# DLRM tower: split float32r Gram products, smaller one-hot groups, id-row slots in rotation, and on-chip buffers that share space

A Trainium2 kernel in raw Bass, reviewed for correctness before it was run.

## The reference

~~~python
import numpy as np
import jax
import jax.numpy as jnp
def _softmax(x, axis=-1):
    return jax.nn.softmax(x, axis=axis)
def _gelu(x):
    return jax.nn.gelu(x, approximate=True)
def _silu(x):
    return jax.nn.silu(x)
def _sigmoid(x):
    return jax.nn.sigmoid(x)
def _layernorm(x, axis=-1, eps=1e-05):
    m = jnp.mean(x, axis=axis, keepdims=True)
    v = jnp.var(x, axis=axis, keepdims=True)
    return (x - m) / jnp.sqrt(v + eps)
def _scatter_add(tgt, idx, src, axis=0):
    return tgt.at[idx].add(src)
def _segment_sum(src, seg, n):
    return jax.ops.segment_sum(src, seg, n)
kernel_name = 'mk_dlrm_tower_d1_rec_r8_786a94'
def setup_inputs(seed: int=0):
    np.random.seed(seed)
    _w = jnp.asarray
    def _rec_inputs():
        import jax
        import jax.numpy as jnp
        _tk = jax.random.key(seed)
        dense_ctx = jax.random.normal(jax.random.fold_in(_tk, 190), (2048, 16), jnp.float32)
        ids = jnp.stack([jax.random.randint(jax.random.fold_in(_tk, 200 + f), (2048,), 0, v, jnp.int32) for f, v in enumerate([12500, 12500, 125000, 12500, 1000, 1250, 1250, 12500, 1250, 12500, 1250, 1250, 12500, 1000, 1250, 12500, 1250, 12500, 1000, 1000, 1250, 1000, 1000, 1000, 1250, 1250, 1250])], axis=1)
        tbl_0 = 0.05 * jax.random.normal(jax.random.fold_in(_tk, 500 + 0), (12500, 128), jnp.float32)
        tbl_1 = 0.05 * jax.random.normal(jax.random.fold_in(_tk, 500 + 1), (12500, 128), jnp.float32)
        tbl_2 = 0.05 * jax.random.normal(jax.random.fold_in(_tk, 500 + 2), (125000, 128), jnp.float32)
        tbl_3 = 0.05 * jax.random.normal(jax.random.fold_in(_tk, 500 + 3), (12500, 128), jnp.float32)
        tbl_4 = 0.05 * jax.random.normal(jax.random.fold_in(_tk, 500 + 4), (1000, 128), jnp.float32)
        tbl_5 = 0.05 * jax.random.normal(jax.random.fold_in(_tk, 500 + 5), (1250, 128), jnp.float32)
        tbl_6 = 0.05 * jax.random.normal(jax.random.fold_in(_tk, 500 + 6), (1250, 128), jnp.float32)
        tbl_7 = 0.05 * jax.random.normal(jax.random.fold_in(_tk, 500 + 7), (12500, 128), jnp.float32)
        tbl_8 = 0.05 * jax.random.normal(jax.random.fold_in(_tk, 500 + 8), (1250, 128), jnp.float32)
        tbl_9 = 0.05 * jax.random.normal(jax.random.fold_in(_tk, 500 + 9), (12500, 128), jnp.float32)
        tbl_10 = 0.05 * jax.random.normal(jax.random.fold_in(_tk, 500 + 10), (1250, 128), jnp.float32)
        tbl_11 = 0.05 * jax.random.normal(jax.random.fold_in(_tk, 500 + 11), (1250, 128), jnp.float32)
        tbl_12 = 0.05 * jax.random.normal(jax.random.fold_in(_tk, 500 + 12), (12500, 128), jnp.float32)
        tbl_13 = 0.05 * jax.random.normal(jax.random.fold_in(_tk, 500 + 13), (1000, 128), jnp.float32)
        tbl_14 = 0.05 * jax.random.normal(jax.random.fold_in(_tk, 500 + 14), (1250, 128), jnp.float32)
        tbl_15 = 0.05 * jax.random.normal(jax.random.fold_in(_tk, 500 + 15), (12500, 128), jnp.float32)
        tbl_16 = 0.05 * jax.random.normal(jax.random.fold_in(_tk, 500 + 16), (1250, 128), jnp.float32)
        tbl_17 = 0.05 * jax.random.normal(jax.random.fold_in(_tk, 500 + 17), (12500, 128), jnp.float32)
        tbl_18 = 0.05 * jax.random.normal(jax.random.fold_in(_tk, 500 + 18), (1000, 128), jnp.float32)
        tbl_19 = 0.05 * jax.random.normal(jax.random.fold_in(_tk, 500 + 19), (1000, 128), jnp.float32)
        tbl_20 = 0.05 * jax.random.normal(jax.random.fold_in(_tk, 500 + 20), (1250, 128), jnp.float32)
        tbl_21 = 0.05 * jax.random.normal(jax.random.fold_in(_tk, 500 + 21), (1000, 128), jnp.float32)
        tbl_22 = 0.05 * jax.random.normal(jax.random.fold_in(_tk, 500 + 22), (1000, 128), jnp.float32)
        tbl_23 = 0.05 * jax.random.normal(jax.random.fold_in(_tk, 500 + 23), (1000, 128), jnp.float32)
        tbl_24 = 0.05 * jax.random.normal(jax.random.fold_in(_tk, 500 + 24), (1250, 128), jnp.float32)
        tbl_25 = 0.05 * jax.random.normal(jax.random.fold_in(_tk, 500 + 25), (1250, 128), jnp.float32)
        tbl_26 = 0.05 * jax.random.normal(jax.random.fold_in(_tk, 500 + 26), (1250, 128), jnp.float32)
        _rk = jax.random.fold_in(_tk, 7)
        W_top1 = 0.0521996 * jax.random.normal(jax.random.fold_in(_tk, 801), (367, 512), jnp.float32)
        W_top2 = 0.0441942 * jax.random.normal(jax.random.fold_in(_tk, 802), (512, 256), jnp.float32)
        W_top3 = 0.0625 * jax.random.normal(jax.random.fold_in(_tk, 803), (256, 1), jnp.float32)
        b_top1 = jnp.zeros((512,), jnp.float32)
        b_top2 = jnp.zeros((256,), jnp.float32)
        return (dense_ctx, ids, tbl_0, tbl_1, tbl_2, tbl_3, tbl_4, tbl_5, tbl_6, tbl_7, tbl_8, tbl_9, tbl_10, tbl_11, tbl_12, tbl_13, tbl_14, tbl_15, tbl_16, tbl_17, tbl_18, tbl_19, tbl_20, tbl_21, tbl_22, tbl_23, tbl_24, tbl_25, tbl_26, W_top1, b_top1, W_top2, b_top2, W_top3)
    dense_ctx, ids, tbl_0, tbl_1, tbl_2, tbl_3, tbl_4, tbl_5, tbl_6, tbl_7, tbl_8, tbl_9, tbl_10, tbl_11, tbl_12, tbl_13, tbl_14, tbl_15, tbl_16, tbl_17, tbl_18, tbl_19, tbl_20, tbl_21, tbl_22, tbl_23, tbl_24, tbl_25, tbl_26, W_top1, b_top1, W_top2, b_top2, W_top3 = _rec_inputs()
    def _L0_rec_setup():
        import jax, jax.numpy as jnp
        import numpy as np
        def _tri_indices(num_feas):
            return np.array([i * num_feas + j for j in range(1, num_feas) for i in range(j)], dtype=np.int32)
        key = jax.random.key(seed)
        batch, num_feas, embed_dim = (2048, 27, 128)
        inputs = jax.random.normal(key, (batch, num_feas, embed_dim), dtype=jnp.float32)
        return {'inputs': inputs, 'num_feas': num_feas}
    _L0_rec_all = _L0_rec_setup()
    _L0_rec_in = {k: v for k, v in _L0_rec_all.items() if k in ()}
    del _L0_rec_all
    return {'dense_ctx': dense_ctx, 'ids': ids, 'tbl_0': tbl_0, 'tbl_1': tbl_1, 'tbl_2': tbl_2, 'tbl_3': tbl_3, 'tbl_4': tbl_4, 'tbl_5': tbl_5, 'tbl_6': tbl_6, 'tbl_7': tbl_7, 'tbl_8': tbl_8, 'tbl_9': tbl_9, 'tbl_10': tbl_10, 'tbl_11': tbl_11, 'tbl_12': tbl_12, 'tbl_13': tbl_13, 'tbl_14': tbl_14, 'tbl_15': tbl_15, 'tbl_16': tbl_16, 'tbl_17': tbl_17, 'tbl_18': tbl_18, 'tbl_19': tbl_19, 'tbl_20': tbl_20, 'tbl_21': tbl_21, 'tbl_22': tbl_22, 'tbl_23': tbl_23, 'tbl_24': tbl_24, 'tbl_25': tbl_25, 'tbl_26': tbl_26, 'W_top1': W_top1, 'b_top1': b_top1, 'W_top2': W_top2, 'b_top2': b_top2, 'W_top3': W_top3}
def reference(dense_ctx, ids, tbl_0, tbl_1, tbl_2, tbl_3, tbl_4, tbl_5, tbl_6, tbl_7, tbl_8, tbl_9, tbl_10, tbl_11, tbl_12, tbl_13, tbl_14, tbl_15, tbl_16, tbl_17, tbl_18, tbl_19, tbl_20, tbl_21, tbl_22, tbl_23, tbl_24, tbl_25, tbl_26, W_top1, b_top1, W_top2, b_top2, W_top3):
    import jax
    import jax.numpy as jnp
    def _L0_rec_ref(inputs, num_feas):
        import jax, jax.numpy as jnp
        import numpy as np
        def _tri_indices(num_feas):
            return np.array([i * num_feas + j for j in range(1, num_feas) for i in range(j)], dtype=np.int32)
        dot = jnp.einsum('bnd,bmd->bnm', inputs, inputs)
        idx = jnp.asarray(_tri_indices(num_feas))
        flat = dot.reshape(inputs.shape[0], num_feas * num_feas)
        return flat[:, idx]
    e = jnp.stack([tbl_0[ids[:, 0]], tbl_1[ids[:, 1]], tbl_2[ids[:, 2]], tbl_3[ids[:, 3]], tbl_4[ids[:, 4]], tbl_5[ids[:, 5]], tbl_6[ids[:, 6]], tbl_7[ids[:, 7]], tbl_8[ids[:, 8]], tbl_9[ids[:, 9]], tbl_10[ids[:, 10]], tbl_11[ids[:, 11]], tbl_12[ids[:, 12]], tbl_13[ids[:, 13]], tbl_14[ids[:, 14]], tbl_15[ids[:, 15]], tbl_16[ids[:, 16]], tbl_17[ids[:, 17]], tbl_18[ids[:, 18]], tbl_19[ids[:, 19]], tbl_20[ids[:, 20]], tbl_21[ids[:, 21]], tbl_22[ids[:, 22]], tbl_23[ids[:, 23]], tbl_24[ids[:, 24]], tbl_25[ids[:, 25]], tbl_26[ids[:, 26]]], axis=1)
    z = _L0_rec_ref(e, 27)
    z = z.reshape(z.shape[0], -1)
    h = jnp.concatenate([z, dense_ctx], axis=1)
    h = jnp.maximum(h @ W_top1 + b_top1, 0.0)
    h = jnp.maximum(h @ W_top2 + b_top2, 0.0)
    y = h @ W_top3
    return y
_drawn_inputs = setup_inputs
def setup_inputs(seed=0):
    import zlib
    import numpy as np
    out = dict(_drawn_inputs(seed))
    spreads = {'b_top1': (0.0, 0.1), 'b_top2': (0.0, 0.1)}
    factors = {}
    for name, (base, spread) in spreads.items():
        noise = np.random.default_rng([zlib.crc32(name.encode()), seed]).standard_normal(out[name].shape)
        drawn = base * np.exp(spread * noise) if base else spread * noise
        out[name] = jnp.asarray(drawn.astype(out[name].dtype))
    for name, factor in factors.items():
        out[name] = (out[name] * factor).astype(out[name].dtype)
    return out
~~~

## The kernel before

This version passed the check below.

~~~python
from contextlib import ExitStack
import concourse.bass as bass
from concourse import mybir
P = 128
F32 = mybir.dt.float32
F32R = mybir.dt.float32r
I32 = mybir.dt.int32
ONE_HOT = (4, 13, 18, 19, 20, 21, 22, 23, 24)
ROWS_PER_CHUNK = 125
ALU = mybir.AluOpType
ACT = mybir.ActivationFunctionType
def dlrm_tower(nc, dense, ids, idsT, tables, w1, b1, w2, b2, w3, y):
    B, FEATS = ids.shape
    D = tables[0].shape[1]
    DENSE = dense.shape[1]
    H1, H2 = w2.shape
    FLAT = w1.shape[0]
    PAIRS = FEATS * (FEATS - 1) // 2
    assert D == P and FLAT == PAIRS + DENSE
    TILE = P
    TT = 4
    BLOCK = TILE * TT
    BLOCKS = B // BLOCK
    ROWS = 32
    J = P // ROWS
    G = BLOCK // J
    GT = TILE // J
    N = FEATS - 1
    PER_BANK = 4
    GATHERED = [f for f in range(FEATS) if f not in ONE_HOT]
    GF = len(GATHERED)
    QUADS = -(-GF // PER_BANK)
    HALF = BLOCK // 2
    HT = HALF // TILE
    O = len(ONE_HOT)
    R = ROWS_PER_CHUNK
    CHUNKS = [tables[f].shape[0] // R for f in ONE_HOT]
    MAXC = max(CHUNKS)
    GROUP = MAXC // 2
    SLOTS = 4
    GH = 2 * O
    O_FIRST = (O + 1) // 2
    STEPS = O + HT * QUADS
    STAGES = 4
    assert all(tables[f].shape[0] == R * c and c % 2 == 0 for f, c in zip(ONE_HOT, CHUNKS))
    assert 2 * GH % SLOTS == 0 and 2 * STEPS % 2 == 0
    UNIT = 2 * PER_BANK
    UNITS = GT // UNIT
    ZB = -(-N // PER_BANK)
    KC = -(-FLAT // P)
    C1 = H1 // P
    C2 = H2 // P
    def quad(q):
        return GATHERED[q * PER_BANK:(q + 1) * PER_BANK]
    assert all(quad(q)[-1] - quad(q)[0] == len(quad(q)) - 1 for q in range(QUADS))
    def group_chunks(o, i):
        return range(i * CHUNKS[o] // 2, (i + 1) * CHUNKS[o] // 2)
    def one_hot_step(o):
        return o if o < O_FIRST else o + QUADS
    def quad_step(t, q):
        return O_FIRST + q if t == 0 else O + QUADS + q
    ctx = ExitStack()
    with ctx:
        def sb(name, shape, dt=F32):
            return ctx.enter_context(nc.sbuf_tensor(name, shape, dt))
        def ps(name, shape):
            return ctx.enter_context(nc.psum_tensor(name, shape, F32))
        def sem(name):
            return ctx.enter_context(nc.semaphore(name))
        idx = sb("idx", [P, TT, FEATS], I32)
        emb = sb("emb", [P, 2, GF, D])
        tbl_parts = sb("tbl_parts", [R, 2, sum(CHUNKS), D], F32R)
        ids_rows = sb("ids_rows", [R, O, HALF], I32)
        one_hot = sb("one_hot", [R, SLOTS, GROUP, HALF], F32R)
        row_i = sb("row_i", [R, MAXC], I32)
        row_of = sb("row_of", [R, MAXC])
        embT = sb("embT", [P, 2, TILE, ROWS])
        gram = sb("gram", [P, N, G])
        flat = sb("flat", [P, J, FLAT])
        flatT = sb("flatT", [P, KC, BLOCK])
        h1T = sb("h1T", [P, C1, BLOCK])
        h2T = sb("h2T", [P, C2, BLOCK])
        y_sb = sb("y_sb", [1, BLOCK])
        w1_sb = sb("w1_sb", [P, KC, H1])
        w2_sb = sb("w2_sb", [P, C1, H2])
        w3_sb = sb("w3_sb", [P, C2])
        b1_sb = sb("b1_sb", [P, C1])
        b2_sb = sb("b2_sb", [P, C2])
        ident = sb("ident", [P, P])
        gram_flat = gram[0:R, :, :].rearrange("p n g -> p (n g)")
        stage = [gram_flat[:, 0:MAXC * D], gram_flat[:, MAXC * D:2 * MAXC * D],
                 h1T[0:R, :, :].rearrange("p c n -> p (c n)")[:, 0:MAXC * D],
                 flatT[0:R, :, :].rearrange("p c n -> p (c n)")[:, 0:MAXC * D]]
        part_at = [sum(CHUNKS[:o]) for o in range(O)]
        embT_ps = [ps(f"embT_ps{i}", [P, 512]) for i in range(2)]
        gram_ps = [ps(f"gram_ps{i}", [P, 2, 512]) for i in range(2)]
        late_ps = [ps(f"late_ps{i}", [P, 512]) for i in range(2)]
        ident_zeroed = sem("ident_zeroed")
        ident_ready = sem("ident_ready")
        pad_zeroed = sem("pad_zeroed")
        weights_loaded = sem("weights_loaded")
        idx_loaded = [sem(f"idx_loaded{t}") for t in range(TT)]
        gathered = [[sem(f"gathered{b}_{q}") for q in range(QUADS)] for b in range(2)]
        gather_allowed = sem("gather_allowed")
        turned = sem("turned")
        rows_numbered = sem("rows_numbered")
        row_of_ready = sem("row_of_ready")
        staged = [sem(f"staged{i}") for i in range(STAGES)]
        high_ready = sem("high_ready")
        low_ready = sem("low_ready")
        ids_loaded = [sem(f"ids_loaded{o}") for o in range(O)]
        one_hot_built = sem("one_hot_built")
        one_hot_used = sem("one_hot_used")
        embT_ready = sem("embT_ready")
        dotted = sem("dotted")
        gram_ready = sem("gram_ready")
        z_turned = sem("z_turned")
        flat_ready = sem("flat_ready")
        dense_loaded = sem("dense_loaded")
        flat_turned = sem("flat_turned")
        flatT_ready = sem("flatT_ready")
        h1_summed = sem("h1_summed")
        h1_ready = sem("h1_ready")
        h2_summed = sem("h2_summed")
        h2_ready = sem("h2_ready")
        y_summed = sem("y_summed")
        y_ready = sem("y_ready")
        y_stored = sem("y_stored")
        block = ctx.enter_context(nc.Block())
        def each_block(eng, body):
            body(0)
            with eng.Fori(1, BLOCKS) as s:
                body(s)
        def first(s):
            return isinstance(s, int) and s == 0
        @block.sync
        def _(sp):
            def load_idx(s, t):
                if not first(s):
                    sp.wait_ge(turned, QUADS * (TT * (s - 1) + t + 1))
                sp.dma_start(idx[:, t, :], ids[bass.ds(s * BLOCK + t * TILE, TILE), :]).then_inc(idx_loaded[t], 16)
            def load_ids(s, half):
                for o, f in enumerate(ONE_HOT):
                    if not (first(s) and half == 0):
                        sp.wait_ge(one_hot_built, GH * (2 * s + half - 1) + 2 * (o + 1))
                    src = idsT[f:f + 1, bass.ds(s * BLOCK + half * HALF, HALF)].to_broadcast([R, HALF])
                    sp.dma_start(ids_rows[:, o, :], src).then_inc(ids_loaded[o], 16)
            def load_dense(s):
                if not first(s):
                    sp.wait_ge(flat_turned, KC * s)
                src = dense[bass.ds(s * BLOCK, BLOCK), :].rearrange("(g j) f -> g j f", j=J)
                sp.dma_start(flat[:, :, PAIRS:FLAT], src).then_inc(dense_loaded, 16)
            load_idx(0, 0)
            load_ids(0, 0)
            for t in range(1, TT):
                load_idx(0, t)
            for k in range(KC):
                rows = min(P, FLAT - k * P)
                sp.dma_start(w1_sb[0:rows, k, :], w1[k * P:k * P + rows, :]).then_inc(weights_loaded, 16)
            sp.dma_start(w2_sb[:, :, :], w2.rearrange("(k p) n -> p k n", p=P)).then_inc(weights_loaded, 16)
            sp.dma_start(w3_sb[:, :], w3).then_inc(weights_loaded, 16)
            sp.dma_start(b1_sb[:, :], b1).then_inc(weights_loaded, 16)
            sp.dma_start(b2_sb[:, :], b2).then_inc(weights_loaded, 16)
            load_dense(0)
            load_ids(0, 1)
            with sp.Fori(1, BLOCKS) as s:
                for half in range(2):
                    for t in range(half * HT, (half + 1) * HT):
                        load_idx(s, t)
                    load_ids(s, half)
                load_dense(s)
        @block.gpsimd
        def _(pool):
            pool.memset(ident[:, :], 0.0).then_inc(ident_zeroed, 1)
            pool.wait_ge(ident_zeroed, 1)
            pool.affine_select(out=ident[:, :], in_=ident[:, :], compare_op=ALU.not_equal, fill=1.0, base=0,
                               pattern=[[-1, P]], channel_multiplier=1).then_inc(ident_ready, 1)
            pool.iota(row_i[:, :], pattern=[[R, MAXC]], base=0, channel_multiplier=1).then_inc(rows_numbered, 1)
            def gathers(s):
                for t in range(TT):
                    pool.wait_ge(idx_loaded[t], 16 * (s + 1))
                    for q in range(QUADS):
                        if not (first(s) and t < 2):
                            pool.wait_ge(turned, QUADS * (TT * s + t - 2) + q + 1)
                        pool.sem_inc(gather_allowed, 1)
                        for i, f in enumerate(quad(q)):
                            pool.indirect_dma_start(
                                emb[:, t % 2, q * PER_BANK + i, :], None, tables[f][:, :],
                                bass.IndirectOffsetOnAxis(ap=idx[:, t, f:f + 1], axis=0),
                            ).then_inc(gathered[t % 2][q], 16)
            each_block(pool, gathers)
        @block.tensor
        def _(pe):
            pe.wait_ge(ident_ready, 1)
            pe.wait_ge(pad_zeroed, 2)
            def bank_free(s, half, step):
                if not (first(s) and half == 0 and step < 2):
                    pe.wait_ge(embT_ready, STEPS * (2 * s + half) + step - 1)
            def read_one_hot(s, half, o):
                step = one_hot_step(o)
                bank_free(s, half, step)
                out = embT_ps[(half * STEPS + step) % 2][:, 0:HALF]
                if first(s) and half == 0:
                    pe.wait_ge(low_ready, o + 1)
                for i in range(2):
                    k = 2 * o + i
                    pe.wait_ge(one_hot_built, GH * (2 * s + half) + k + 1)
                    for c, chunk in enumerate(group_chunks(o, i)):
                        for part in range(2):
                            last = pe.matmul(out, tbl_parts[:, part, part_at[o] + chunk, :],
                                             one_hot[:, (half * GH + k) % SLOTS, c, :],
                                             start=(chunk == 0 and part == 0),
                                             stop=(chunk == CHUNKS[o] - 1 and part == 1))
                    last.then_inc(one_hot_used, 1)
            def turn(s, t):
                half = t // HT
                for q in range(QUADS):
                    step = quad_step(t % HT, q)
                    pe.wait_ge(gathered[t % 2][q], 16 * len(quad(q)) * (2 * s + t // 2 + 1))
                    bank_free(s, half, step)
                    for i in range(len(quad(q))):
                        last = pe.transpose(embT_ps[(half * STEPS + step) % 2][:, i * P:(i + 1) * P],
                                            emb[:, t % 2, q * PER_BANK + i, :], ident[:, :])
                    last.then_inc(turned, 1)
            def dots(s, t):
                for u in range(UNITS):
                    if not (first(s) and t == 0 and u < 2):
                        pe.wait_ge(gram_ready, UNITS * (TT * s + t) + u - 1)
                    for i in range(UNIT):
                        c = (u * UNIT + i) * J
                        o = gram_ps[u % 2][:, i // PER_BANK, (i % PER_BANK) * J * N:(i % PER_BANK + 1) * J * N]
                        last = pe.matmul(o, embT[:, t % 2, c:c + J, :], embT[:, t % 2, c:c + J, 1:FEATS],
                                         start=True, stop=True)
                    last.then_inc(dotted, 1)
            def turn_dots(s):
                pe.wait_ge(gram_ready, UNITS * TT * (s + 1))
                if not first(s):
                    pe.wait_ge(y_ready, s)
                for z in range(ZB):
                    if z >= 2:
                        pe.wait_ge(flat_ready, ZB * s + z - 1)
                    for i, n in enumerate(range(z * PER_BANK, min(N, (z + 1) * PER_BANK))):
                        last = pe.transpose(late_ps[z % 2][:, i * P:(i + 1) * P], gram[:, n, :], ident[:, :])
                    last.then_inc(z_turned, 1)
            def turn_flat(s):
                pe.wait_ge(flat_ready, ZB * (s + 1))
                pe.wait_ge(dense_loaded, 16 * (s + 1))
                for k in range(KC):
                    rows = min(P, FLAT - k * P)
                    if k >= 2:
                        pe.wait_ge(flatT_ready, KC * s + k - 1)
                    for j in range(J):
                        last = pe.transpose(late_ps[(ZB + k) % 2][0:rows, j * P:(j + 1) * P],
                                            flat[:, j, k * P:k * P + rows], ident[:, :])
                    last.then_inc(flat_turned, 1)
            def layer1(s):
                pe.wait_ge(flatT_ready, KC * (s + 1))
                for c in range(C1):
                    if c >= 2:
                        pe.wait_ge(h1_ready, C1 * s + c - 1)
                    for k in range(KC):
                        rows = min(P, FLAT - k * P)
                        last = pe.matmul(late_ps[(ZB + KC + c) % 2][:, :], w1_sb[0:rows, k, c * P:(c + 1) * P],
                                         flatT[0:rows, k, :], start=(k == 0), stop=(k == KC - 1))
                    last.then_inc(h1_summed, 1)
            def layer2(s):
                pe.wait_ge(h1_ready, C1 * (s + 1))
                for c in range(C2):
                    for k in range(C1):
                        last = pe.matmul(late_ps[(ZB + KC + C1 + c) % 2][:, :], w2_sb[:, k, c * P:(c + 1) * P],
                                         h1T[:, k, :], start=(k == 0), stop=(k == C1 - 1))
                    last.then_inc(h2_summed, 1)
            def layer3(s):
                pe.wait_ge(h2_ready, C2 * (s + 1))
                for k in range(C2):
                    last = pe.matmul(late_ps[(ZB + KC + C1 + C2) % 2][0:1, :], w3_sb[:, k:k + 1], h2T[:, k, :],
                                     start=(k == 0), stop=(k == C2 - 1))
                last.then_inc(y_summed, 1)
            def body(s):
                for half in range(2):
                    for o in range(O_FIRST):
                        read_one_hot(s, half, o)
                    if half == 0 and not first(s):
                        turn_dots(s - 1)
                    turn(s, half * HT)
                    for o in range(O_FIRST, O):
                        read_one_hot(s, half, o)
                    turn(s, half * HT + 1)
                    if not first(s):
                        if half == 0:
                            turn_flat(s - 1)
                        else:
                            layer2(s - 1)
                    pe.wait_ge(embT_ready, STEPS * (2 * s + half + 1))
                    dots(s, half * HT)
                    dots(s, half * HT + 1)
                    if not first(s):
                        if half == 0:
                            layer1(s - 1)
                        else:
                            layer3(s - 1)
                if first(s):
                    pe.wait_ge(weights_loaded, 16 * (KC + 4))
            each_block(pe, body)
            turn_dots(BLOCKS - 1)
            turn_flat(BLOCKS - 1)
            layer1(BLOCKS - 1)
            layer2(BLOCKS - 1)
            layer3(BLOCKS - 1)
        @block.vector
        def _(dve):
            for b in range(2):
                dve.memset(embT[:, b, :, FEATS:ROWS], 0.0).then_inc(pad_zeroed, 1)
            dve.wait_ge(rows_numbered, 1)
            dve.tensor_copy(row_of[:, :], row_i[:, :]).then_inc(row_of_ready, 1)
            dve.wait_ge(row_of_ready, 1)
            def split_low(o):
                at = slice(part_at[o], part_at[o] + CHUNKS[o])
                raw = stage[o % STAGES][:, 0:CHUNKS[o] * D].rearrange("p (c d) -> p c d", d=D)
                dve.wait_ge(high_ready, o + 1)
                dve.tensor_tensor(tbl_parts[:, 1, at, :], raw, tbl_parts[:, 0, at, :].bitcast(F32),
                                  ALU.subtract).then_inc(low_ready, 1)
            def build(s, half, o):
                dve.wait_ge(ids_loaded[o], 16 * (2 * s + half + 1))
                for i in range(2):
                    k = 2 * o + i
                    if not (first(s) and half == 0 and k < SLOTS):
                        dve.wait_ge(one_hot_used, GH * (2 * s + half) + k - SLOTS + 1)
                    for c, chunk in enumerate(group_chunks(o, i)):
                        last = dve.tensor_scalar(one_hot[:, (half * GH + k) % SLOTS, c, :], ids_rows[:, o, :],
                                                 row_of[:, chunk:chunk + 1], None, ALU.is_equal)
                    last.then_inc(one_hot_built, 1)
            def copy_dots(s):
                if not first(s):
                    dve.wait_ge(flat_turned, KC * s)
                for z in range(ZB):
                    dve.wait_ge(z_turned, ZB * s + z + 1)
                    for i, n in enumerate(range(z * PER_BANK + 1, min(N, (z + 1) * PER_BANK) + 1)):
                        at = n * (n - 1) // 2
                        last = dve.tensor_copy(
                            flat[:, :, at:at + n],
                            late_ps[z % 2][:, i * P:(i + 1) * P].rearrange("p (j m) -> p j m", j=J)[:, :, 0:n])
                    last.then_inc(flat_ready, 1)
            def body(s):
                for half in range(2):
                    for o in range(O):
                        if half == 0 and o == O_FIRST and not first(s):
                            copy_dots(s - 1)
                        if first(s) and half == 0:
                            split_low(o)
                        build(s, half, o)
            each_block(dve, body)
            copy_dots(BLOCKS - 1)
        @block.scalar
        def _(act):
            def load_table(o):
                f = ONE_HOT[o]
                act.dma_start(stage[o % STAGES][:, 0:CHUNKS[o] * D].rearrange("p (c d) -> p c d", d=D),
                              tables[f].rearrange("(c p) d -> p c d", p=R)).then_inc(staged[o % STAGES], 16)
            def split_high(o):
                raw = stage[o % STAGES][:, 0:CHUNKS[o] * D].rearrange("p (c d) -> p c d", d=D)
                act.wait_ge(staged[o % STAGES], 16 * (o // STAGES + 1))
                act.copy(tbl_parts[:, 0, part_at[o]:part_at[o] + CHUNKS[o], :], raw).then_inc(high_ready, 1)
            def copy_one_hot(s, half, o):
                step = one_hot_step(o)
                act.wait_ge(one_hot_used, GH * (2 * s + half) + 2 * (o + 1))
                act.copy(embT[:, :, :, ONE_HOT[o]],
                         embT_ps[(half * STEPS + step) % 2][:, 0:HALF].rearrange("p (t c) -> p t c", t=HT),
                         ).then_inc(embT_ready, 1)
            def copy_turned(s, t):
                half = t // HT
                for q in range(QUADS):
                    step = quad_step(t % HT, q)
                    n = len(quad(q))
                    act.wait_ge(turned, QUADS * (TT * s + t) + q + 1)
                    act.copy(
                        embT[:, t % 2, :, quad(q)[0]:quad(q)[0] + n].rearrange("p c f -> p f c"),
                        embT_ps[(half * STEPS + step) % 2][:, 0:n * P].rearrange("p (f c) -> p f c", f=n),
                    ).then_inc(embT_ready, 1)
            def copy_gram(s, t):
                if t == 0 and not first(s):
                    act.wait_ge(z_turned, ZB * s)
                for u in range(UNITS):
                    act.wait_ge(dotted, UNITS * (TT * s + t) + u + 1)
                    g = t * GT + u * UNIT
                    for j in range(J):
                        rows = slice(j * ROWS, (j + 1) * ROWS)
                        src = gram_ps[u % 2][rows, :, 0:PER_BANK * J * N].rearrange(
                            "p b (g j n) -> p b g j n", g=PER_BANK, j=J)[:, :, :, j, :]
                        dst = gram[rows, :, g:g + UNIT].rearrange("p n (b g) -> p b g n", b=2)
                        last = act.copy(dst, src)
                    last.then_inc(gram_ready, 1)
            def copy_flat(s):
                for k in range(KC):
                    rows = min(P, FLAT - k * P)
                    act.wait_ge(flat_turned, KC * s + k + 1)
                    act.copy(flatT[0:rows, k, :], late_ps[(ZB + k) % 2][0:rows, :]).then_inc(flatT_ready, 1)
            def relu1(s):
                for c in range(C1):
                    act.wait_ge(h1_summed, C1 * s + c + 1)
                    act.activation(h1T[:, c, :], late_ps[(ZB + KC + c) % 2][:, :], ACT.Relu,
                                   bias=b1_sb[:, c:c + 1]).then_inc(h1_ready, 1)
            def relu2(s):
                for c in range(C2):
                    act.wait_ge(h2_summed, C2 * s + c + 1)
                    act.activation(h2T[:, c, :], late_ps[(ZB + KC + C1 + c) % 2][:, :], ACT.Relu,
                                   bias=b2_sb[:, c:c + 1]).then_inc(h2_ready, 1)
            def store(s):
                act.wait_ge(y_summed, s + 1)
                if not first(s):
                    act.wait_ge(y_stored, 16 * s)
                act.copy(y_sb[0:1, :].rearrange("a (g j) -> a j g", j=J),
                         late_ps[(ZB + KC + C1 + C2) % 2][0:1, :].rearrange("a (j g) -> a j g", j=J),
                         ).then_inc(y_ready, 1)
                act.wait_ge(y_ready, s + 1)
                act.dma_start(y[bass.ds(s * BLOCK, BLOCK), :].rearrange("n a -> a n"),
                              y_sb[0:1, :]).then_inc(y_stored, 16)
            def body(s):
                for half in range(2):
                    if not (first(s) and half == 0):
                        act.wait_ge(dotted, UNITS * HT * (2 * s + half))
                    for o in range(O_FIRST):
                        copy_one_hot(s, half, o)
                    copy_turned(s, half * HT)
                    for o in range(O_FIRST, O):
                        copy_one_hot(s, half, o)
                    copy_turned(s, half * HT + 1)
                    if not first(s):
                        if half == 0:
                            copy_flat(s - 1)
                        else:
                            relu2(s - 1)
                    if first(s) and half == 0:
                        act.wait_ge(low_ready, O)
                    copy_gram(s, half * HT)
                    copy_gram(s, half * HT + 1)
                    if not first(s):
                        if half == 0:
                            relu1(s - 1)
                        else:
                            store(s - 1)
                if first(s):
                    act.wait_ge(weights_loaded, 16 * (KC + 4))
            for o in range(STAGES):
                load_table(o)
            for o in range(O):
                split_high(o)
                if o >= 1 and o - 1 + STAGES < O:
                    act.wait_ge(low_ready, o)
                    load_table(o - 1 + STAGES)
            each_block(act, body)
            copy_flat(BLOCKS - 1)
            relu1(BLOCKS - 1)
            relu2(BLOCKS - 1)
            store(BLOCKS - 1)
            act.wait_ge(y_stored, 16 * BLOCKS)
def kernel(**inputs):
    import numpy as np
    import concourse.bacc as bacc
    from concourse.bass_utils import run_bass_kernel_spmd
    arrays = {name: np.ascontiguousarray(a) for name, a in inputs.items()}
    for name in ("b_top1", "b_top2", "W_top3"):
        arrays[name] = np.ascontiguousarray(arrays[name].reshape(-1, P).T)
    arrays["idsT"] = np.ascontiguousarray(arrays["ids"].T)
    nc = bacc.Bacc("TRN2", target_bir_lowering=False, num_devices=1)
    ap = {name: nc.dram_tensor(f"in_{name}", a.shape, mybir.dt.from_np(a.dtype), kind="ExternalInput").ap()
          for name, a in arrays.items()}
    feats = arrays["ids"].shape[1]
    y = nc.dram_tensor("out_y", (arrays["ids"].shape[0], 1), F32, kind="ExternalOutput").ap()
    dlrm_tower(nc, ap["dense_ctx"], ap["ids"], ap["idsT"], [ap[f"tbl_{f}"] for f in range(feats)], ap["W_top1"], ap["b_top1"],
               ap["W_top2"], ap["b_top2"], ap["W_top3"], y)
    r = run_bass_kernel_spmd(nc, [{f"in_{name}": a for name, a in arrays.items()}], core_ids=[0])
    return r.results[0]["out_y"]
~~~

## The change

The change replaces the float32 pair products with three float32r products over a high and a low part of each embedding. One-hot lookups deliver both parts side by side in one PSUM bank, and for gathered rows ScalarE writes the rounded part while VectorE writes the remainder. To make room, `flat` moves into `h1T`, `h2T` into `flatT`, the id rows rotate through four slots, and the one-hot matrices are built in groups of two chunks over six slots. Feature 24 becomes a gathered feature, and table splitting is spread through the first half block.

~~~diff
--- before.py
+++ after.py
@@ -4,9 +4,9 @@
 P = 128
 F32 = mybir.dt.float32
 F32R = mybir.dt.float32r
 I32 = mybir.dt.int32
-ONE_HOT = (4, 13, 18, 19, 20, 21, 22, 23, 24)
+ONE_HOT = (4, 13, 18, 19, 20, 21, 22, 23)
 ROWS_PER_CHUNK = 125
 ALU = mybir.AluOpType
 ACT = mybir.ActivationFunctionType
 def dlrm_tower(nc, dense, ids, idsT, tables, w1, b1, w2, b2, w3, y):
@@ -35,16 +35,20 @@
     O = len(ONE_HOT)
     R = ROWS_PER_CHUNK
     CHUNKS = [tables[f].shape[0] // R for f in ONE_HOT]
     MAXC = max(CHUNKS)
-    GROUP = MAXC // 2
-    SLOTS = 4
-    GH = 2 * O
-    O_FIRST = (O + 1) // 2
+    GROUP = 2
+    GROUPS = [c // GROUP for c in CHUNKS]
+    GROUP_AT = [sum(GROUPS[:o]) for o in range(O + 1)]
+    GH = GROUP_AT[O]
+    SLOTS = 6
+    ID_SLOTS = O // 2
+    O_FIRST = O // 2
+    O_AHEAD = 1
     STEPS = O + HT * QUADS
     STAGES = 4
-    assert all(tables[f].shape[0] == R * c and c % 2 == 0 for f, c in zip(ONE_HOT, CHUNKS))
-    assert 2 * GH % SLOTS == 0 and 2 * STEPS % 2 == 0
+    assert all(tables[f].shape[0] == R * c and c % GROUP == 0 for f, c in zip(ONE_HOT, CHUNKS))
+    assert 2 * GH % SLOTS == 0 and max(GROUPS) * O_AHEAD <= SLOTS
     UNIT = 2 * PER_BANK
     UNITS = GT // UNIT
     ZB = -(-N // PER_BANK)
     KC = -(-FLAT // P)
@@ -52,10 +56,8 @@
     C2 = H2 // P
     def quad(q):
         return GATHERED[q * PER_BANK:(q + 1) * PER_BANK]
     assert all(quad(q)[-1] - quad(q)[0] == len(quad(q)) - 1 for q in range(QUADS))
-    def group_chunks(o, i):
-        return range(i * CHUNKS[o] // 2, (i + 1) * CHUNKS[o] // 2)
     def one_hot_step(o):
         return o if o < O_FIRST else o + QUADS
     def quad_step(t, q):
         return O_FIRST + q if t == 0 else O + QUADS + q
@@ -69,25 +71,26 @@
             return ctx.enter_context(nc.semaphore(name))
         idx = sb("idx", [P, TT, FEATS], I32)
         emb = sb("emb", [P, 2, GF, D])
         tbl_parts = sb("tbl_parts", [R, 2, sum(CHUNKS), D], F32R)
-        ids_rows = sb("ids_rows", [R, O, HALF], I32)
+        ids_rows = sb("ids_rows", [R, ID_SLOTS, HALF], I32)
         one_hot = sb("one_hot", [R, SLOTS, GROUP, HALF], F32R)
         row_i = sb("row_i", [R, MAXC], I32)
         row_of = sb("row_of", [R, MAXC])
-        embT = sb("embT", [P, 2, TILE, ROWS])
+        embT = sb("embT", [P, 2, 2, TILE, ROWS], F32R)
         gram = sb("gram", [P, N, G])
-        flat = sb("flat", [P, J, FLAT])
         flatT = sb("flatT", [P, KC, BLOCK])
         h1T = sb("h1T", [P, C1, BLOCK])
-        h2T = sb("h2T", [P, C2, BLOCK])
         y_sb = sb("y_sb", [1, BLOCK])
         w1_sb = sb("w1_sb", [P, KC, H1])
         w2_sb = sb("w2_sb", [P, C1, H2])
         w3_sb = sb("w3_sb", [P, C2])
         b1_sb = sb("b1_sb", [P, C1])
         b2_sb = sb("b2_sb", [P, C2])
         ident = sb("ident", [P, P])
+        flat = h1T[:, :, :].rearrange("p c n -> p (c n)")[:, 0:J * FLAT].rearrange("p (j k) -> p j k", j=J)
+        h2T = flatT
+        embT_feats = embT[:, :, :, :, :].rearrange("p t k c f -> p t k f c")
         gram_flat = gram[0:R, :, :].rearrange("p n g -> p (n g)")
         stage = [gram_flat[:, 0:MAXC * D], gram_flat[:, MAXC * D:2 * MAXC * D],
                  h1T[0:R, :, :].rearrange("p c n -> p (c n)")[:, 0:MAXC * D],
                  flatT[0:R, :, :].rearrange("p c n -> p (c n)")[:, 0:MAXC * D]]
@@ -107,12 +110,13 @@
         row_of_ready = sem("row_of_ready")
         staged = [sem(f"staged{i}") for i in range(STAGES)]
         high_ready = sem("high_ready")
         low_ready = sem("low_ready")
-        ids_loaded = [sem(f"ids_loaded{o}") for o in range(O)]
+        ids_loaded = [sem(f"ids_loaded{i}") for i in range(ID_SLOTS)]
         one_hot_built = sem("one_hot_built")
         one_hot_used = sem("one_hot_used")
         embT_ready = sem("embT_ready")
+        embT_low_ready = sem("embT_low_ready")
         dotted = sem("dotted")
         gram_ready = sem("gram_ready")
         z_turned = sem("z_turned")
         flat_ready = sem("flat_ready")
@@ -140,15 +144,16 @@
                     sp.wait_ge(turned, QUADS * (TT * (s - 1) + t + 1))
                 sp.dma_start(idx[:, t, :], ids[bass.ds(s * BLOCK + t * TILE, TILE), :]).then_inc(idx_loaded[t], 16)
             def load_ids(s, half):
                 for o, f in enumerate(ONE_HOT):
-                    if not (first(s) and half == 0):
-                        sp.wait_ge(one_hot_built, GH * (2 * s + half - 1) + 2 * (o + 1))
+                    if not (first(s) and half == 0 and o < ID_SLOTS):
+                        sp.wait_ge(one_hot_built, GH * (2 * s + half - (o < ID_SLOTS)) +
+                                   GROUP_AT[(o - ID_SLOTS) % O + 1])
                     src = idsT[f:f + 1, bass.ds(s * BLOCK + half * HALF, HALF)].to_broadcast([R, HALF])
-                    sp.dma_start(ids_rows[:, o, :], src).then_inc(ids_loaded[o], 16)
+                    sp.dma_start(ids_rows[:, o % ID_SLOTS, :], src).then_inc(ids_loaded[o % ID_SLOTS], 16)
             def load_dense(s):
                 if not first(s):
-                    sp.wait_ge(flat_turned, KC * s)
+                    sp.wait_ge(h2_summed, C2 * s)
                 src = dense[bass.ds(s * BLOCK, BLOCK), :].rearrange("(g j) f -> g j f", j=J)
                 sp.dma_start(flat[:, :, PAIRS:FLAT], src).then_inc(dense_loaded, 16)
             load_idx(0, 0)
             load_ids(0, 0)
@@ -160,10 +165,11 @@
             sp.dma_start(w2_sb[:, :, :], w2.rearrange("(k p) n -> p k n", p=P)).then_inc(weights_loaded, 16)
             sp.dma_start(w3_sb[:, :], w3).then_inc(weights_loaded, 16)
             sp.dma_start(b1_sb[:, :], b1).then_inc(weights_loaded, 16)
             sp.dma_start(b2_sb[:, :], b2).then_inc(weights_loaded, 16)
+            load_ids(0, 1)
+            sp.wait_ge(low_ready, O)
             load_dense(0)
-            load_ids(0, 1)
             with sp.Fori(1, BLOCKS) as s:
                 for half in range(2):
                     for t in range(half * HT, (half + 1) * HT):
                         load_idx(s, t)
@@ -192,25 +198,33 @@
         @block.tensor
         def _(pe):
             pe.wait_ge(ident_ready, 1)
             pe.wait_ge(pad_zeroed, 2)
+            turned_steps = [quad_step(t, q) for t in range(HT) for q in range(QUADS)]
             def bank_free(s, half, step):
-                if not (first(s) and half == 0 and step < 2):
-                    pe.wait_ge(embT_ready, STEPS * (2 * s + half) + step - 1)
+                if first(s) and half == 0 and step < 2:
+                    return
+                before = (step - 2) % STEPS
+                behind = 2 * s + half - (step < 2)
+                if before in turned_steps:
+                    pe.wait_ge(embT_low_ready, HT * QUADS * behind + turned_steps.index(before) + 1)
+                else:
+                    pe.wait_ge(embT_ready, STEPS * behind + before + 1)
             def read_one_hot(s, half, o):
                 step = one_hot_step(o)
                 bank_free(s, half, step)
-                out = embT_ps[(half * STEPS + step) % 2][:, 0:HALF]
                 if first(s) and half == 0:
                     pe.wait_ge(low_ready, o + 1)
-                for i in range(2):
-                    k = 2 * o + i
+                for i in range(GROUPS[o]):
+                    k = GROUP_AT[o] + i
                     pe.wait_ge(one_hot_built, GH * (2 * s + half) + k + 1)
-                    for c, chunk in enumerate(group_chunks(o, i)):
+                    for c in range(GROUP):
+                        chunk = i * GROUP + c
                         for part in range(2):
-                            last = pe.matmul(out, tbl_parts[:, part, part_at[o] + chunk, :],
+                            last = pe.matmul(embT_ps[(half * STEPS + step) % 2][:, part * HALF:(part + 1) * HALF],
+                                             tbl_parts[:, part, part_at[o] + chunk, :],
                                              one_hot[:, (half * GH + k) % SLOTS, c, :],
-                                             start=(chunk == 0 and part == 0),
+                                             start=(chunk == 0 and part == 0), skip_group_check=True,
                                              stop=(chunk == CHUNKS[o] - 1 and part == 1))
                     last.then_inc(one_hot_used, 1)
             def turn(s, t):
                 half = t // HT
@@ -227,11 +241,14 @@
                     if not (first(s) and t == 0 and u < 2):
                         pe.wait_ge(gram_ready, UNITS * (TT * s + t) + u - 1)
                     for i in range(UNIT):
                         c = (u * UNIT + i) * J
+                        high, low = (embT[:, t % 2, part, c:c + J, :] for part in range(2))
+                        high_right, low_right = high[:, :, 1:FEATS], low[:, :, 1:FEATS]
                         o = gram_ps[u % 2][:, i // PER_BANK, (i % PER_BANK) * J * N:(i % PER_BANK + 1) * J * N]
-                        last = pe.matmul(o, embT[:, t % 2, c:c + J, :], embT[:, t % 2, c:c + J, 1:FEATS],
-                                         start=True, stop=True)
+                        pe.matmul(o, high, high_right, start=True, stop=False)
+                        pe.matmul(o, high, low_right, start=False, stop=False)
+                        last = pe.matmul(o, low, high_right, start=False, stop=True)
                     last.then_inc(dotted, 1)
             def turn_dots(s):
                 pe.wait_ge(gram_ready, UNITS * TT * (s + 1))
                 if not first(s):
@@ -291,8 +308,9 @@
                             turn_flat(s - 1)
                         else:
                             layer2(s - 1)
                     pe.wait_ge(embT_ready, STEPS * (2 * s + half + 1))
+                    pe.wait_ge(embT_low_ready, HT * QUADS * (2 * s + half + 1))
                     dots(s, half * HT)
                     dots(s, half * HT + 1)
                     if not first(s):
                         if half == 0:
@@ -309,9 +327,9 @@
             layer3(BLOCKS - 1)
         @block.vector
         def _(dve):
             for b in range(2):
-                dve.memset(embT[:, b, :, FEATS:ROWS], 0.0).then_inc(pad_zeroed, 1)
+                dve.memset(embT[:, b, :, :, FEATS:ROWS].bitcast(F32), 0.0).then_inc(pad_zeroed, 1)
             dve.wait_ge(rows_numbered, 1)
             dve.tensor_copy(row_of[:, :], row_i[:, :]).then_inc(row_of_ready, 1)
             dve.wait_ge(row_of_ready, 1)
             def split_low(o):
@@ -320,20 +338,32 @@
                 dve.wait_ge(high_ready, o + 1)
                 dve.tensor_tensor(tbl_parts[:, 1, at, :], raw, tbl_parts[:, 0, at, :].bitcast(F32),
                                   ALU.subtract).then_inc(low_ready, 1)
             def build(s, half, o):
-                dve.wait_ge(ids_loaded[o], 16 * (2 * s + half + 1))
-                for i in range(2):
-                    k = 2 * o + i
+                dve.wait_ge(ids_loaded[o % ID_SLOTS], 16 * (2 * (2 * s + half) + o // ID_SLOTS + 1))
+                for i in range(GROUPS[o]):
+                    k = GROUP_AT[o] + i
                     if not (first(s) and half == 0 and k < SLOTS):
                         dve.wait_ge(one_hot_used, GH * (2 * s + half) + k - SLOTS + 1)
-                    for c, chunk in enumerate(group_chunks(o, i)):
-                        last = dve.tensor_scalar(one_hot[:, (half * GH + k) % SLOTS, c, :], ids_rows[:, o, :],
+                    for c in range(GROUP):
+                        chunk = i * GROUP + c
+                        last = dve.tensor_scalar(one_hot[:, (half * GH + k) % SLOTS, c, :], ids_rows[:, o % ID_SLOTS, :],
                                                  row_of[:, chunk:chunk + 1], None, ALU.is_equal)
                     last.then_inc(one_hot_built, 1)
+            def turned_low(s, t):
+                half = t // HT
+                for q in range(QUADS):
+                    step = quad_step(t % HT, q)
+                    n = len(quad(q))
+                    f = slice(quad(q)[0], quad(q)[0] + n)
+                    dve.wait_ge(embT_ready, STEPS * (2 * s + half) + step + 1)
+                    dve.tensor_tensor(
+                        embT_feats[:, t % 2, 1, f, :],
+                        embT_ps[(half * STEPS + step) % 2][:, 0:n * P].rearrange("p (f c) -> p f c", f=n),
+                        embT_feats[:, t % 2, 0, f, :].bitcast(F32), ALU.subtract).then_inc(embT_low_ready, 1)
             def copy_dots(s):
                 if not first(s):
-                    dve.wait_ge(flat_turned, KC * s)
+                    dve.wait_ge(h2_summed, C2 * s)
                 for z in range(ZB):
                     dve.wait_ge(z_turned, ZB * s + z + 1)
                     for i, n in enumerate(range(z * PER_BANK + 1, min(N, (z + 1) * PER_BANK) + 1)):
                         at = n * (n - 1) // 2
@@ -343,17 +373,21 @@
                     last.then_inc(flat_ready, 1)
             def body(s):
                 for half in range(2):
                     for o in range(O):
-                        if half == 0 and o == O_FIRST and not first(s):
-                            copy_dots(s - 1)
                         if first(s) and half == 0:
                             split_low(o)
                         build(s, half, o)
+                        if o == O_FIRST - 1 + O_AHEAD:
+                            if half == 0 and not first(s):
+                                copy_dots(s - 1)
+                            turned_low(s, half * HT)
+                    turned_low(s, half * HT + 1)
             each_block(dve, body)
             copy_dots(BLOCKS - 1)
         @block.scalar
         def _(act):
+            SPLIT_AHEAD = 2
             def load_table(o):
                 f = ONE_HOT[o]
                 act.dma_start(stage[o % STAGES][:, 0:CHUNKS[o] * D].rearrange("p (c d) -> p c d", d=D),
                               tables[f].rearrange("(c p) d -> p c d", p=R)).then_inc(staged[o % STAGES], 16)
@@ -362,22 +396,21 @@
                 act.wait_ge(staged[o % STAGES], 16 * (o // STAGES + 1))
                 act.copy(tbl_parts[:, 0, part_at[o]:part_at[o] + CHUNKS[o], :], raw).then_inc(high_ready, 1)
             def copy_one_hot(s, half, o):
                 step = one_hot_step(o)
-                act.wait_ge(one_hot_used, GH * (2 * s + half) + 2 * (o + 1))
-                act.copy(embT[:, :, :, ONE_HOT[o]],
-                         embT_ps[(half * STEPS + step) % 2][:, 0:HALF].rearrange("p (t c) -> p t c", t=HT),
+                act.wait_ge(one_hot_used, GH * (2 * s + half) + GROUP_AT[o + 1])
+                act.copy(embT_feats[:, :, :, ONE_HOT[o], :],
+                         embT_ps[(half * STEPS + step) % 2][:, :].rearrange("p (k t c) -> p t k c", k=2, t=HT),
                          ).then_inc(embT_ready, 1)
             def copy_turned(s, t):
                 half = t // HT
                 for q in range(QUADS):
                     step = quad_step(t % HT, q)
                     n = len(quad(q))
                     act.wait_ge(turned, QUADS * (TT * s + t) + q + 1)
-                    act.copy(
-                        embT[:, t % 2, :, quad(q)[0]:quad(q)[0] + n].rearrange("p c f -> p f c"),
-                        embT_ps[(half * STEPS + step) % 2][:, 0:n * P].rearrange("p (f c) -> p f c", f=n),
-                    ).then_inc(embT_ready, 1)
+                    act.copy(embT_feats[:, t % 2, 0, quad(q)[0]:quad(q)[0] + n, :],
+                             embT_ps[(half * STEPS + step) % 2][:, 0:n * P].rearrange("p (f c) -> p f c", f=n),
+                             ).then_inc(embT_ready, 1)
             def copy_gram(s, t):
                 if t == 0 and not first(s):
                     act.wait_ge(z_turned, ZB * s)
                 for u in range(UNITS):
@@ -418,13 +451,17 @@
             def body(s):
                 for half in range(2):
                     if not (first(s) and half == 0):
                         act.wait_ge(dotted, UNITS * HT * (2 * s + half))
-                    for o in range(O_FIRST):
+                    for o in range(O):
+                        if first(s) and half == 0:
+                            if o + SPLIT_AHEAD < O:
+                                split_high(o + SPLIT_AHEAD)
                         copy_one_hot(s, half, o)
-                    copy_turned(s, half * HT)
-                    for o in range(O_FIRST, O):
-                        copy_one_hot(s, half, o)
+                        if first(s) and half == 0 and o + STAGES < O:
+                            load_table(o + STAGES)
+                        if o == O_FIRST - 1:
+                            copy_turned(s, half * HT)
                     copy_turned(s, half * HT + 1)
                     if not first(s):
                         if half == 0:
                             copy_flat(s - 1)
@@ -442,13 +479,10 @@
                 if first(s):
                     act.wait_ge(weights_loaded, 16 * (KC + 4))
             for o in range(STAGES):
                 load_table(o)
-            for o in range(O):
+            for o in range(SPLIT_AHEAD):
                 split_high(o)
-                if o >= 1 and o - 1 + STAGES < O:
-                    act.wait_ge(low_ready, o)
-                    load_table(o - 1 + STAGES)
             each_block(act, body)
             copy_flat(BLOCKS - 1)
             relu1(BLOCKS - 1)
             relu2(BLOCKS - 1)
~~~

## The check

The check is the build for the chip, then a run in the instruction-level simulator with its race detector on. The run must end, and the outputs must be finite and agree with the reference within bounds. The ways it can end:

A. it passes
B. a data race: two accesses to the same memory (SBUF, PSUM or DRAM) that nothing orders, a PSUM bank conflict among them
C. a semaphore race: a wait that different increments can meet, or an increment or clear that is not ordered with a wait and can change what the wait sees
D. deadlock or hang: instructions wait on each other for ever, whether the build finds the cycle, the simulator stops, or the run times out
E. NaN or inf turns up in an output or on the way
F. wrong values: finite, but they differ from the reference by more than the check allows
G. a read of memory that was never written or still holds another tile's data, or an access out of bounds
H. the build refuses the kernel: no space, an operand or instruction that the hardware rules do not allow, or a check of the builder such as low-precision accumulation
I. the chip stops the program with an error

## The review, before the run

**Constants.** `CHUNKS` is 8,8,8,8,10,8,8,8. `GROUP_AT` is 0,4,8,12,16,21,25,29,33, so GH=33, STEPS=18 and QUADS=5, with the last quad holding features 24 to 26. `2*GH % SLOTS` is 66 % 6 = 0, so slots keep phase across blocks. SBUF comes to about 209,950 bytes per partition, under about 208 KiB.

**embT_ps banks.** Steps run 0–3 one-hot, 4–8 quads, 9–12 one-hot, 13–17 quads.
- `bank_free` looks two steps back. A turned step waits `embT_low_ready`; a one-hot step waits `embT_ready`.
- Step 9 looks at 7 and waits low ≥ 4. Step 0 of the next half looks at 16 and waits 10·behind+9.
- DVE reads a bank only after `embT_ready` for that step, so it never reads beside ACT.

**Two sums in one bank.** Only part 0 of chunk 0 has `start`. The Trainium skill's PSUM page says that this clears the written-bits of the whole 2 KiB bank, so the first part-1 matmul overwrites. Columns are disjoint, and ACT reads all 512 after the last matmul.

**embT.** ACT waits `dotted` ≥ 8·(2s+half) before the next half. DVE's low writes follow `embT_ready`, so they inherit that order. PE waits both counters before `dots`. Pads of both parts are zeroed and `pad_zeroed` is awaited. One-hot and quad features are disjoint bytes.

**one_hot.** The global index modulo 6 is the slot; the wait `one_hot_used` ≥ index−5 matches. Before `turned_low`, DVE builds through o=4 (k=20) and needs used ≥ 15. PE reaches 16 from o=0..3 alone, so the lookahead closes no cycle.

**ids_rows.** Loading o=4..7 waits for builds of o−4 in the same half; o<4 waits for o+4 of the previous half. The two loads per slot and half are separated by a build that waited for the earlier load, so increments on `ids_loaded` do not mix. `load_ids(0,0)` stalls SP until 16 builds, which do not need the later `idx` tiles.

**flat inside h1T.** `relu1` follows `flat_turned` through ACT's own `copy_flat`. `load_dense(s)` and `copy_dots(s)` wait `h2_summed` ≥ C2·s, so layer 2 of the previous block has read `h1T`. For block s that layer runs in the second half of `body(s)`, before the data is needed. Staging in `h1T` is guarded by `sp.wait_ge(low_ready, O)`.

**h2T inside flatT.** `relu2` follows every `h1_summed`, so layer 1 has finished reading. `copy_flat` of the next block follows `store`, which waited `y_summed`.

**Staging.** `load_table(o+4)` follows `copy_one_hot(o)`. That waited for PE matmuls which waited `low_ready` ≥ o+1, so both readers of the slot are done. `split_high(o+2)` precedes `copy_one_hot(o)`, so DVE's `split_low` is not starved. `copy_gram` still waits `low_ready` 8 before using `gram`.

**Gram groups.** Each three-product chain closes before the next `start` in its bank, and 104 columns fit four times.

**Numerics.** The dropped low·low term is negligible, and high plus low recovers nearly all of each float32 value.

**Least trust.** The build is the open point. The pads are written through `.bitcast(F32)` while PE reads them as float32r in the stationary operand. The moving operand starts at an odd column, with runs of 26. A strict rule on float32r producers or alignment would refuse this. The run of 26 and the output of 104 are even, the partition start is 0, and zeros are exact in any rounding. `skip_group_check` covers the interleaved sums.

Chances: A 73%, B 6%, C 2%, D 4%, E 1%, F 3%, G 1%, H 9%, I 1%.

Forecast: A

## The result

The version passed the check.

## An earlier try

An earlier version of this change failed with a data race:

~~~text
RaceCondition: Single-core race (core 0)
WRITE(h1T) without proper synchronization with prior op WRITE(h1T) that updates staged2 to 32, but this WRITE only waited on staged2 >= 16. Both are SDMA packets (numbered per (queue, engine) ring, over the whole run, in the order their producers registered them): prior is packets on HWDGE queue of Activation (qActDynamicHW) engines 0,1,2,3,4 (#6 on engine 0); current is packets on HWDGE queue of SP (qSPDynamicHW) engines 0,1,2,3,4,5,6,7,8,9,10,11,12,13,14,15 (#19 on engine 0): different DMA queues, and nothing but a waited semaphore orders packets across queues. Remedy: wait the earlier DMA's [cut]
Prior Instruction I-3956 : ACT DMACopy out=[dt.float32@h1T_set:[[2048, 125], [128, 8], [1, 128]]] in=[dt.float32@in_tbl_22_set:[[128, 125], [16000, 8], [1, 128]]] queue=qActDynamicHW mode=Copy oob_is_err=True cce_op=AluOpType.bypass single_packet=False ant_dge_precooked=True  update:S[staged2]+=16
[cut]
~~~

From that version to this one:

~~~diff
--- before.py
+++ after.py
@@ -166,8 +166,9 @@
             sp.dma_start(w3_sb[:, :], w3).then_inc(weights_loaded, 16)
             sp.dma_start(b1_sb[:, :], b1).then_inc(weights_loaded, 16)
             sp.dma_start(b2_sb[:, :], b2).then_inc(weights_loaded, 16)
+            load_ids(0, 1)
+            sp.wait_ge(low_ready, O)
             load_dense(0)
-            load_ids(0, 1)
             with sp.Fori(1, BLOCKS) as s:
                 for half in range(2):
                     for t in range(half * HT, (half + 1) * HT):
~~~

## Why

The version passed, so the build accepted it and the race detector found nothing. Most of what follows is read from the code. One place is decided by the earlier try.

**Staging tables and `flat` share `h1T`.** `stage[2]` lies in `h1T` and is filled twice, by tables o=2 and o=6, so `staged2` ends at 32. `load_dense(0)` writes columns 351 to 366 of each `j` of `flat`; for `j` = 0 and 1 these lie inside the 1,024 elements per row that each of those loads fills.

In the earlier try SP's strongest earlier wait came from `load_ids(0, 0)`. Its last load needs `one_hot_built` ≥ `GROUP_AT[4]` = 16, so o=3 is built and `split_high(2)` has seen `staged2` ≥ 16. That is the 16 in the message; nothing covered the load of `tbl_22`.

The fix moved `load_ids(0, 1)` ahead and added `sp.wait_ge(low_ready, O)`. `low_ready` = 8 includes `split_low(6)`, which needs `high_ready` ≥ 7. `split_high(6)` comes after `staged2` ≥ 32, and both readers of the slot are then done.

The moved loads wait for `one_hot_built` up to 33 + 16 = 49, which DVE reaches only after `split_low(7)`. By this count either edit alone would order the two writes; neither was run alone. The move adds no cycle: these builds do not need `load_dense(0)`, whose first reader is `turn_flat(0)` in the next block.

**`flat` and `h1T` in later blocks.** `load_dense` and `copy_dots` now wait with `h2_summed, C2 * s`, so layer 2 has read `h1T` before `flat` overwrites it. In `load_dense` the old `flat_turned` wait would let new dense columns land before layer 2 of the previous block has read `h1T` (not run); `copy_dots` also waits for `z_turned`, which PE raises after that layer. By the declared sizes the buffers take 209,952 bytes per partition. A separate `h2T` (4,096) or `flat` (5,872) would pass the roughly 208 KiB that the Trainium skill's SBUF page calls usable.

**A second reader of `embT_ps`.** ACT copies a turned quad first, then DVE reads the same bank in `turned_low` after `embT_ready`. PE reuses a turned bank only after `pe.wait_ge(embT_low_ready, HT * QUADS * behind + turned_steps.index(before) + 1)`. For step 9 that is 10·behind + 4; for step 0 of the next half, 10·behind + 9. Waiting for `embT_ready` alone would let PE write while DVE reads (not run).

**Lookahead.** Before `turned_low`, DVE builds through k=20, which needs `one_hot_used` ≥ 15; PE gives 16 from o=0 to 3. With `O_AHEAD = 2`, k=22 would need 17, while PE is already held at step 6, which in the first half block waits for `embT_low_ready` ≥ 1, and DVE supplies that only later. That is a deadlock, and the assert `max(GROUPS) * O_AHEAD <= SLOTS` refuses it, since 10 > 6 (not run).

**Two sums in one bank.** Only `start=(chunk == 0 and part == 0)` clears. The skill's PSUM page says such a clear covers the whole 2 KiB bank, so the first low product overwrites and later products add. A second `start` on part 1 would make chunk 1 of the high part overwrite chunk 0 (not run).

**Id slots.** Two loads of one slot are separated by a build that waited for the first, so increments of `ids_loaded` do not mix.

**Numerics.** Only low·low is dropped from the Gram products. The pass shows the error is within bounds, but not its size. No run shown left out a product, one of the `h2_summed` waits or `skip_group_check`.

## On a chip

The one-bank accumulation of the high and low sums rests on the whole-bank clear that the skill's PSUM page reports as measured on trn2. How the chip rounds float32r, and so how close the three-product Gram comes there, is supported by nothing shown; timing on a chip is open too.

## The review in hindsight

The forecast was right. The step that matters most in the light of the earlier try is "Staging in `h1T` is guarded by `sp.wait_ge(low_ready, O)`": it named one of the two edits that separate the failing version from this one. The lookahead count, "needs used ≥ 15. PE reaches 16 from o=0..3 alone", closed the most plausible deadlock with numbers, and the SBUF sum of about 209,950 bytes agrees with the declared sizes.

One gap is real. The staging line was stated without the count behind it: `staged2` reaches 32, and `low_ready` = 8 covers the second fill. The review also did not look at the new position of `load_ids(0, 1)`, which holds SP until `one_hot_built` is 49 before `load_dense(0)`; that needed a check for a cycle and turns out to have none.

The place named as least trusted, the build of the float32r operands, was accepted. The 9% on H was a fair reserve, since the code alone does not show what the builder requires of float32r operands.

## What to carry to other kernels

When a buffer is laid over space used for staging at start-up, count every fill of that space and check that each new writer comes after the last fill and all its readers. In the earlier try a transitive wait covered only the first fill, 16 of 32. When a buffer gains a second reader, or an alias gains a later user, check that the reuse wait covers every reader, directly or through a reader that itself waited for the others. Recount the lookahead of builds against slots whenever an engine gets extra work between them.
